# A change to a kernel

A Trainium2 kernel in raw Bass. Each change is traced through the code before it is run; then its result is given, and at the end why.

## The inputs

From the reference program:

~~~python
kernel_name = 'mk_seq_postln_d1_jaxref_r8_6d6125'
~~~

The reference program's inputs, by name, type and shape:

~~~text
L0_attn_x: float32 [16, 512, 128]
L0_attn_w_qkv: float32 [384, 128]
L0_attn_w_proj: float32 [128, 128]
L0_attn_q_norm_w: float32 [8]
L0_attn_k_norm_w: float32 [8]
L0_ffn_w_q: float32 [2048, 128]
L0_ffn_keys: float32 [8, 32, 2, 128]
L0_ffn_expert_down: float32 [1024, 128]
L0_ffn_expert_up: float32 [1024, 128]
L0_ffn_norm_w: float32 [128]
~~~

## The kernel

This version passes the check below. Parts that the changes do not touch are left out, as marked.

~~~python
import concourse.bass as bass
from concourse import mybir
from contextlib import ExitStack
from itertools import islice
class Signal:
    def __init__(self, sem, per_batch, seed=0):
        self.sem, self.per_batch, self.seed = sem, per_batch, seed
    def value(self, b, n):
        assert self.seed + n >= 1 or (isinstance(b, int) and b * self.per_batch + self.seed + n >= 1)
        return b * self.per_batch + (self.seed + n)
def attention_then_peer_layer(nc, x, w_qkv, w_proj, q_norm_w, k_norm_w, w_q, keys, expert_down, expert_up,
                              norm_w, rope_table, out):
    fp32, bf16, fp16, u16, i32 = (
        mybir.dt.float32, mybir.dt.bfloat16, mybir.dt.float16, mybir.dt.uint16, mybir.dt.int32)
    ALU, ACT, AX = mybir.AluOpType, mybir.ActivationFunctionType, mybir.AxisListType
    P = 128
    BATCH, T, D = x.shape
    NT = T // P
    NH, HD = 16, 8
    NPAIR = NH // 2
    SLOTS = 8
    SCALE = float(HD) ** -0.5
    H, NK, TOPK = keys.shape[0], keys.shape[1], 8
    NEXP = expert_down.shape[0]
    NHI = NEXP // P
    NCAND = 20
    SAFE_SCORE = 64.0
    LN_EPS, RMS_EPS = 1e-5, 1e-6
    NEG = -1e30
    KC_AT = [0, 512, 1024, 896]
    PCOLS = 1280
    UNITS = 5 * 2
    NG = NH // 4
    ctx = ExitStack()
    with ctx:
        def sb(name, shape, dt):
            return ctx.enter_context(nc.sbuf_tensor(name, shape, dt))
        def pb(name):
            return ctx.enter_context(nc.psum_tensor(name, [P, 512], fp32))
        def sem(name):
            return ctx.enter_context(nc.semaphore(name))
# ... lines 42 to 89 left out
        fsel = sb("fsel", [P, NT, H, TOPK], fp32)
        psel = sb("psel", [P, 2, H, TOPK], u16)
        gat = sb("gat", [P, 2, H, NCAND, TOPK], fp16)
        qk_r = gat[:, :, :, :, :].rearrange("p a h c k -> p (a h c k)").bitcast(fp32)[:, 0:512]\
            .rearrange("p (s t h d) -> p s t h d", s=2, t=2, h=NH)
        esel = sb("esel", [P, NT, H * TOPK], fp32)
        eint = sb("eint", [P, 2, P], u16)
        elo = sb("elo", [P, 2, P], u16)
        ehi = sb("ehi", [P, 2, P], u16)
        wpart = sb("wpart", [P, 3, 2, P], bf16)
        wrest = sb("wrest", [P, 2, P], fp32)
        onehot = sb("onehot", [P, P, 2, P], bf16)
        hot_hi = sb("hot_hi", [P, NHI, 2 * P], bf16)
        whot = sb("whot", [P, 3, 2, NHI, P], bf16)
        hid = sb("hid", [P, NHI, T], fp32)
        tmp = onehot[:, :, :, :].rearrange("p a b c -> p (a b c)").bitcast(fp32)
        wq_raw = tmp[:, 0:2048].rearrange("p (g d) -> p g d", g=16)
        keys_raw = tmp[:, 2048:2560].rearrange("p (c s d) -> p c s d", c=2, s=2)
        keysT = tmp[:, 2560:3072]
        wqkv_raw = tmp[:, 3072:3456].rearrange("p (g d) -> p g d", g=3)
        wproj_raw = tmp[:, 3456:3584]
        down_raw = tmp[:, 3584:4608].rearrange("p (g d) -> p g d", g=8)
        rope = tmp[:, 4608:4640].rearrange("p (t c d) -> p t c d", t=NT, c=2)
        qkw = tmp[:, 4640:4656].rearrange("p (s d) -> p s d", s=2)
        qkw_sq = tmp[:, 4656:4672].rearrange("p (s d) -> p s d", s=2)
        pair_sq = tmp[:, 4672:4680].rearrange("p (s d) -> p s d", s=2)
# ... lines 116 to 120 left out
        S = [pb("S0"), pb("S1")]
        OV = pb("OV")
        A = pb("A")
        F = [pb("F0"), pb("F1")]
        G = [pb("G0"), pb("G1")]
        def stacked(bank):
            return bank[:, :].bitcast(bf16).rearrange("p (j t) -> p j t", j=NPAIR)
        w_loaded, const_done, zero_done = sem("w_loaded"), sem("const_done"), sem("zero_done")
        set_tr, set_ev, set_mm, set_w = sem("set_tr"), sem("set_ev"), sem("set_mm"), sem("set_w")
        waits_passed = sem("waits_passed")
        ROOT_STEPS = 11
        def signal(name, per_batch, seed=0):
            return Signal(sem(name), per_batch, seed)
# ... lines 134 to 169 left out
        top2_done = signal("top2_done", NT)
        hotc_done = signal("hotc_done", NT)
        gat_done = signal("gat_done", 2 * NT)
        esel_done = signal("esel_done", NT)
        hid_done = signal("hid_done", NHI, 2)
        dec = signal("dec", 4, 4)
        hot_done = signal("hot_done", 3)
        g_ready = signal("g_ready", 8)
        g_free = signal("g_free", 8, 2)
        ffn_ready = signal("ffn_ready", 1)
        ln2 = signal("ln2", 4, 3 * 4)
        root_alone = signal("root_alone", ROOT_STEPS)
        kept = signal("kept", 1, 1)
        out_ready = signal("out_ready", 1)
        seeded = [out_stored, sims_done, hid_done, kept, rot_done, stack_done, exp_done, pv_done, oT_done, ln1, dec, ln2, cand_done, top1_done, g_free]
        peak_ready = signal("peak_ready", NT * NH)
        peak_done = signal("peak_done", NT * NH)
# ... lines 187 to 190 left out
        A_USES = [(f"o{g}", [(o_done, g + 1)]) for g in range(NG)]
        A_USES += [("oTn", [(oTn_done, 1)]), ("proj", [(ln1, 1)])]
        C_USES = [("xT", [(xT_done, 1)])]
# ... lines 194 to 196 left out
        F_USES = [("xn", [(xn_done, 1)])]
# ... lines 198 to 200 left out
        def pass_wait(eng):
            eng.sem_inc(waits_passed, 1)
        def number(uses, use):
            return [name for name, _ in uses].index(use)
        def wait_read(eng, b, uses, i):
            for s, n in uses[i][1]:
                eng.wait_ge(s.sem, s.value(b, n - s.per_batch if i < 0 else n))
        def a_filled(b, use):
            return a_ready.value(b, number(A_USES, use) + 1)
        def wait_a_empty(eng, b, use):
            wait_read(eng, b, A_USES, number(A_USES, use) - 1)
        def bank_c(use):
            return S[number(C_USES, use) % 2]
        def c_filled(b, use):
            return c_ready.value(b, number(C_USES, use) + 1)
        def wait_c_empty(eng, b, use):
            i = number(C_USES, use) - 2
            if i < 0:
                eng.wait_ge(exp_done.sem, exp_done.value(b, 0))
            else:
                wait_read(eng, b, C_USES, i)
        def bank_f(use):
            return F[number(F_USES, use) % 2]
        def f_filled(b, use):
            return f_ready.value(b, number(F_USES, use) + 1)
        def wait_f_empty(eng, b, use):
            wait_read(eng, b, F_USES, number(F_USES, use) - 2)
        SCORES = [[(0, 0, 0)], [(0, 1, 0), (0, 3, 384)], [(0, 2, 0), (1, 2, 256)],
                  [(1, 0, 0)], [(1, 1, 0), (1, 3, 384)]]
        SIMS_UNIT = 4
        SELECTION_STEP = 34
        WEIGHT_STEPS = list(range(1, 9)) + list(range(13, 29))
        block = ctx.enter_context(nc.Block())
        @block.sync
        def _(sp):
            loads = [
                (wq_raw, w_q.rearrange("(g p) d -> p g d", p=P)),
                (keys_raw, keys.rearrange("(c h) k s d -> (h k) c s d", c=2)),
                (wqkv_raw, w_qkv.rearrange("(g p) d -> p g d", p=P)),
                (wproj_raw, w_proj),
                (down_raw, expert_down.rearrange("(g p) d -> p g d", p=P)),
                (up[:, :, :], expert_up.rearrange("(g p) d -> p g d", p=P)),
                (normw[:, :], norm_w.rearrange("(p a) -> p a", a=1)),
                (qkw[:, 0, :], q_norm_w.rearrange("(a n) -> a n", a=1).to_broadcast([P, HD])),
                (qkw[:, 1, :], k_norm_w.rearrange("(a n) -> a n", a=1).to_broadcast([P, HD])),
                (rope[:, :, :, :], rope_table.rearrange("(t p) c d -> p t c d", p=P)),
            ]
            for dst, src in loads:
                sp.dma_start(dst, src).then_inc(w_loaded, 16)
            def load_xa(b):
                sp.dma_start(xa[:, :, :], x[b].rearrange("(t p) d -> p t d", p=P)).then_inc(xa_loaded.sem, 16)
            def load_xr(b):
                sp.dma_start(xr[:, :, :], x[b].rearrange("(t p) d -> p t d", p=P)).then_inc(xr_loaded.sem, 16)
            def store(b):
                sp.wait_ge(out_ready.sem, out_ready.value(b, 1))
                sp.dma_start(out[b].rearrange("(t p) d -> p t d", p=P), r2[:, :, :]).then_inc(out_stored.sem, 16)
            def next_xa(b):
                sp.wait_ge(c_ready.sem, c_filled(b, "xT"))
                load_xa(b + 1)
            def next_xr(b):
                sp.wait_ge(ln1.sem, ln1.value(b, ln1.per_batch))
                load_xr(b + 1)
            load_xa(0)
            load_xr(0)
            next_xa(0)
            for b in (1, 2):
                next_xa(b)
                next_xr(b - 1)
            with sp.Fori(3, BATCH - 1) as b:
                next_xa(b)
                store(b - 3)
                next_xr(b - 1)
            store(BATCH - 4)
            next_xr(BATCH - 2)
            for b in range(BATCH - 3, BATCH):
                store(b)
            sp.wait_ge(out_stored.sem, out_stored.value(BATCH - 1, 16))
        @block.gpsimd
        def _(pool):
# ... lines 280 to 283 left out
            for m in (ident, ident_b):
                pool.affine_select(out=m[:, :], in_=m[:, :], compare_op=ALU.not_equal, fill=1.0, base=0,
                                   pattern=[[-1, P]], channel_multiplier=1).then_inc(const_done, 1)
            pool.affine_select(out=causal[:, :], in_=causal[:, :], compare_op=ALU.is_ge, fill=NEG, base=0,
                               pattern=[[1, P]], channel_multiplier=-1).then_inc(const_done, 1)
            pool.iota(cand_no[:, :, :], pattern=[[1, NCAND], [0, TOPK]], base=0, channel_multiplier=0).then_inc(const_done, 1)
            pool.wait_ge(const_done, 4)
            def rotate(b, half):
                pool.wait_ge(qn_done.sem, qn_done.value(b, half + 1))
                pool.wait_ge(stack_done.sem, stack_done.value(b, half))
                for i in range(2):
                    for dst, tab in ((qk_a, cosw), (qk_u, sinw)):
                        w = tab[:, 2 * half + i].unsqueeze(2).to_broadcast([P, 2, NH, HD])
                        pool.tensor_tensor(dst[:, :, i], qk_n[:, :, i], w, ALU.mult).then_inc(rope_done.sem, 1)
                pool.wait_ge(rope_done.sem, rope_done.value(b, 4 * half + 4))
                a, u, r = (x[:, :, :, :, :].rearrange("p s t h d -> p (s t h) d") for x in (qk_a, qk_u, qk_r))
                pool.tensor_tensor(r[:, :, 0:4], a[:, :, 0:4], u[:, :, 4:8], ALU.subtract).then_inc(rot_done.sem, 1)
                pool.tensor_tensor(r[:, :, 4:8], a[:, :, 4:8], u[:, :, 0:4], ALU.add).then_inc(rot_done.sem, 1)
            def split(b, half):
                st = stack[:, :, :, :, :, :].rearrange("p s t h c d -> p (s t h) c d")
                u, r = (x[:, :, :, :, :].rearrange("p s t h d -> p (s t h) d") for x in (qk_u, qk_r))
                pool.wait_ge(first_done.sem, first_done.value(b, half + 1))
                pool.tensor_tensor(u, r, st[:, :, 2, :], ALU.subtract).then_inc(rest_done.sem, 1)
                pool.wait_ge(second_done.sem, second_done.value(b, half + 1))
                pool.tensor_tensor(st[:, 0:32, 4, :], u[:, 0:32], st[:, 0:32, 5, :], ALU.subtract)
                pool.tensor_tensor(st[:, 32:64, 0, :], u[:, 32:64], st[:, 32:64, 5, :], ALU.subtract)\
                    .then_inc(stack_done.sem, 1)
# ... lines 311 to 330 left out
            def gather(b, t):
                pool.wait_ge(hotc_done.sem, hotc_done.value(b, t + 1))
                g = gat[:, t % 2]
                pool.tensor_tensor(g, g, cande[:, t % 2].unsqueeze(3).to_broadcast([P, H, NCAND, TOPK]), ALU.mult)\
                    .then_inc(gat_done.sem, 1)
                pool.wait_ge(gat_done.sem, gat_done.value(b, 2 * t + 1))
                pool.tensor_tensor(g[:, :, 0:10], g[:, :, 0:10], g[:, :, 10:20], ALU.add)\
                    .then_inc(gat_done.sem, 1)
            def keep_rows(b):
                pool.wait_ge(ln1.sem, ln1.value(b, ln1.per_batch))
                pool.wait_ge(ln2.sem, ln2.value(b, 1 - ln2.per_batch))
                pass_wait(pool)
                pool.tensor_copy(y[:, :, :], y_new[:, :, :]).then_inc(kept.sem, 1)
            def iteration(b, late, older, nxt):
                if late is not None:
                    candidates(late, 0)
# ... lines 347 to 368 left out
        def _(act):
            act.wait_ge(w_loaded, 160)
            spare_in = normw[0:1, 0:1]
            def normed(b):
                act.wait_ge(f_ready.sem, f_filled(b, "xn"))
                bank = bank_f("xn")
                act.activation(xn[:, :], bank[:, :], ACT.Copy, scale=normw[:, 0:1]).then_inc(xn_done.sem, 1)
            def similarities(b, t):
                act.wait_ge(f_ready.sem, f_filled(b, f"sims{t}"))
                act.wait_ge(top1_done.sem, top1_done.value(b, t - 1))
                bank = bank_f(f"sims{t}")
                act.activation(sims[:, t % 2].rearrange("p s h k -> p (s h k)"), bank[:, :], ACT.Copy)\
                    .then_inc(sims_done.sem, 1)
            def hidden(b, c):
                act.wait_ge(f_ready.sem, f_filled(b, f"hid{c}"))
                bank = bank_f(f"hid{c}")
                act.activation(hid[:, c, :], bank[:, :], ACT.Gelu).then_inc(hid_done.sem, 1)
            def taken_qkv(b, t):
                act.wait_ge(c_ready.sem, c_filled(b, f"qkv{t}"))
                bank = bank_c(f"qkv{t}")
                act.wait_ge(rot_done.sem, rot_done.value(b, t // 2 * 2))
                sides = bank[:, 0:2 * D].rearrange("p (s h d) -> p s h d", s=2, h=NH)
                act.activation(qk_a[:, :, t % 2], sides, ACT.Square)
                act.activation(qk_n[:, :, t % 2], sides, ACT.Copy).then_inc(sq_done.sem, 1)
                act.activation(vp[:, t, :, 0:HD], bank[:, 2 * D:3 * D].rearrange("p (h d) -> p h d", h=NH), ACT.Copy)\
                    .then_inc(v_done.sem, 1)
            def first_parts(b, half):
                st = stack[:, :, :, :, :, :].rearrange("p s t h c d -> p (s t h) c d")
                r = qk_r[:, :, :, :, :].rearrange("p s t h d -> p (s t h) d").unsqueeze(2)\
                    .to_broadcast([P, 64, 3, HD])
                act.wait_ge(rot_done.sem, rot_done.value(b, 2 * half + 2))
                act.activation(st[:, 0:32, 0:3, :], r[:, 0:32], ACT.Copy)
                act.activation(st[:, 32:64, 2:5, :], r[:, 32:64], ACT.Copy).then_inc(first_done.sem, 1)
            def second_parts(b, half):
                st = stack[:, :, :, :, :, :].rearrange("p s t h c d -> p (s t h) c d")
                u = qk_u[:, :, :, :, :].rearrange("p s t h d -> p (s t h) d").unsqueeze(2)\
                    .to_broadcast([P, 64, 2, HD])
                act.wait_ge(rest_done.sem, rest_done.value(b, half + 1))
                act.activation(st[:, 0:32, 3:6:2, :], u[:, 0:32], ACT.Copy)
                act.activation(st[:, 32:64, 1:6:4, :], u[:, 32:64], ACT.Copy).then_inc(second_done.sem, 1)
            def transposed(b, t):
                act.wait_ge(c_ready.sem, c_filled(b, f"Q{t}"))
                act.activation(qT[:, :, t * P:(t + 1) * P], stacked(bank_c(f"Q{t}")), ACT.Copy)\
                    .then_inc(qT_done.sem, 1)
                act.wait_ge(c_ready.sem, c_filled(b, f"K{t}"))
                src = stacked(bank_c(f"K{t}"))
                act.activation(kT[0][0:64, :, t * P:(t + 1) * P], src[0:64], ACT.Copy)
                act.activation(kT[1][64:128, :, t * P:(t + 1) * P], src[64:128], ACT.Copy).then_inc(kT_done.sem, 1)
# ... lines 417 to 430 left out
            def attended(b, g):
                act.wait_ge(pv_done.sem, pv_done.value(b, g + 1))
                if g:
                    act.wait_ge(a_ready.sem, a_filled(b, f"o{g - 1}"))
                act.activation(oT, OV[:, :], ACT.Copy).then_inc(oT_done.sem, 1)
            def iteration(b, late, older, nxt):
                for g in range(NG):
                    if b is not None:
# ... lines 439 to 492 left out
            iteration(BATCH - 1, BATCH - 2, BATCH - 3, None)
            iteration(None, BATCH - 1, BATCH - 2, None)
            iteration(None, None, BATCH - 1, None)
        @block.tensor
        def _(pe):
            pe.wait_ge(w_loaded, 160)
            pe.wait_ge(const_done, 4)
            raw = ([wqkv_raw[:, g, :] for g in range(3)] + [wproj_raw] + [down_raw[:, g, :] for g in range(8)]
                   + [keys_raw[:, c, s, :] for s in range(2) for c in range(2)])
            for bank, quad in zip((S[0], S[1], OV, A), range(4)):
                for i in range(4):
                    last = nc.tensor.transpose(bank[:, i * P:(i + 1) * P], raw[4 * quad + i], ident[:, :])
                last.then_inc(set_tr, 1)
            pe.wait_ge(set_ev, 4)
# ... lines 507 to 515 left out
            def transpose_x(b):
                pe.wait_ge(xa_loaded.sem, xa_loaded.value(b, 16))
                wait_c_empty(pe, b, "xT")
                for t in range(NT):
                    last = nc.tensor.transpose(bank_c("xT")[:, t * P:(t + 1) * P], xa[:, t, :], ident[:, :])
                last.then_inc(c_ready.sem, 1)
            def project_qkv(b, t):
                if t == 0:
                    pe.wait_ge(xT_done.sem, xT_done.value(b, 1))
                wait_c_empty(pe, b, f"qkv{t}")
                nc.tensor.matmul(bank_c(f"qkv{t}")[:, 0:3 * D], xT[:, t * P:(t + 1) * P], wqkvT[:, :], start=True, stop=True)\
                    .then_inc(c_ready.sem, 1)
            def transpose_stack(b, t):
                pe.wait_ge(stack_done.sem, stack_done.value(b, t // 2 + 1))
                for side, use in enumerate("QK"):
                    wait_c_empty(pe, b, f"{use}{t}")
                    st = stack[:, side, t % 2].rearrange("p (j h) s d -> p j (h s d)", h=2)
                    for j in range(NPAIR):
                        last = nc.tensor.transpose(stacked(bank_c(f"{use}{t}"))[:, j, :], st[:, j, :], ident_b[:, :])
                    last.then_inc(c_ready.sem, 1)
# ... lines 536 to 586 left out
            def transpose_o(b, g):
                pe.wait_ge(oT_done.sem, oT_done.value(b, g + 1))
                wait_a_empty(pe, b, f"o{g}")
                for t in range(NT):
                    last = nc.tensor.transpose(A[:, t * P:(t + 1) * P], oT[:, t * P:(t + 1) * P], ident[:, :])
                last.then_inc(a_ready.sem, 1)
            def turn_outputs(b):
                pe.wait_ge(o_done.sem, o_done.value(b, NG))
                wait_a_empty(pe, b, "oTn")
                for t in range(NT):
                    last = nc.tensor.transpose(A[:, t * P:(t + 1) * P],
                                               o[:, t].rearrange("p h d -> p (h d)"), ident[:, :])
                last.then_inc(a_ready.sem, 1)
            def project_out(b):
                pe.wait_ge(oTn_done.sem, oTn_done.value(b, 1))
                wait_a_empty(pe, b, "proj")
                for t in range(NT):
                    last = nc.tensor.matmul(A[:, t * P:(t + 1) * P], oTn[:, t * P:(t + 1) * P], wprojT[:, :],
                                            start=True, stop=True)
                last.then_inc(a_ready.sem, 1)
            def project_similarities(b, t):
                bank = bank_f(f"sims{t}")
                wait_f_empty(pe, b, f"sims{t}")
                pe.wait_ge(xn_done.sem, xn_done.value(b, 1))
                nc.tensor.matmul(bank[:, :], xn[:, t * P:(t + 1) * P],
                                 simW[:, :, :, :].rearrange("p s h k -> p (s h k)"), start=True, stop=True)\
                    .then_inc(f_ready.sem, 1)
            def transpose_yi(b):
                bank = bank_f("xn")
                pe.wait_ge(yi_done.sem, yi_done.value(b, 1))
                wait_f_empty(pe, b, "xn")
                for t in range(NT):
                    last = nc.tensor.transpose(bank[:, t * P:(t + 1) * P], yi[:, t, :], ident[:, :])
                last.then_inc(f_ready.sem, 1)
            def hidden_products(b):
                for c in range(NHI):
                    bank = bank_f(f"hid{c}")
                    wait_f_empty(pe, b, f"hid{c}")
                    nc.tensor.matmul(bank[:, :], downT[:, c * P:(c + 1) * P], xn[:, :], start=True, stop=True)\
                        .then_inc(f_ready.sem, 1)
            def transpose_selection(b):
# ... lines 628 to 630 left out
                for pair in range(2):
                    two = slice(2 * pair, 2 * pair + 2)
                    nc.tensor.transpose(bank[:, pair * P:(pair + 1) * P],
                                        esel[:, two, :].rearrange("p t k -> p (t k)"), ident[:, :])
                    last = nc.tensor.transpose(bank[:, (2 + pair) * P:(3 + pair) * P],
                                               fsel[:, two].rearrange("p t h k -> p (t h k)"), ident[:, :])
                last.then_inc(f_ready.sem, 1)
            def weights(b, part):
                chunk, quarter = part // 4, part % 4
                pair, bank = chunk // 4, G[chunk % 2]
                if part % 16 == 0:
                    pe.wait_ge(hot_done.sem, hot_done.value(b, 2 + pair))
                if quarter == 0:
                    pe.wait_ge(g_free.sem, g_free.value(b, chunk - 1))
                for i in range(8 * quarter, 8 * quarter + 8):
                    t = chunk % 4 * 32 + i
                    for w_part in range(3):
                        last = nc.tensor.matmul(bank[:, 16 * i:16 * i + 16], onehot[:, :, pair, t],
                                                whot[:, w_part, :, :, t],
                                                start=(w_part == 0), stop=(w_part == 2))
                if quarter == 3:
                    last.then_inc(g_ready.sem, 1)
            def expert_outputs(b):
                pe.wait_ge(g_free.sem, g_free.value(b, 8))
                batches = min(3, BATCH - b) if isinstance(b, int) else 3
                pe.wait_ge(oT_done.sem, oT_done.value(b, NG * batches))
                for t in range(NT):
# ... lines 658 to 660 left out
                last.then_inc(ffn_ready.sem, 1)
            def iteration(b, late, older, nxt):
                for step in range(NG * UNITS):
                    g, u = step // UNITS, step % UNITS
# ... lines 665 to 724 left out
        def _(dve):
            for s in seeded:
                dve.sem_inc(s.sem, s.seed)
            spare = (SLOTS - 2) * HD
            rows = stack[:, :, :, :, :, :].rearrange("p s t h c d -> p s (t h) (c d)")
            dve.memset(rows[:, 0, :, spare:], 0.0)
            dve.memset(rows[:, 1, :, spare + 3:], 0.0)
            dve.memset(rows[:, 1, :, spare:spare + 3], 1.0)
            dve.memset(kT[0][64:128, :, :], 0.0)
            dve.memset(kT[1][0:64, :, :], 0.0)
            dve.memset(whot[:, :, :, :, :], 0.0)
            dve.memset(vp[:, :, :, HD:HD + 1], 1.0)
            dve.wait_ge(w_loaded, 160)
            for tab, k in ((cosw, 0), (sinw, 1)):
                for s in range(2):
                    for half in range(2):
                        dve.scalar_tensor_tensor(
                            tab[:, :, s, 4 * half:4 * half + 4], rope[:, :, k, :], float(HD) ** 0.5,
                            qkw[:, s, 4 * half:4 * half + 4].unsqueeze(1).to_broadcast([P, NT, 4]),
                            ALU.mult, ALU.mult)
            dve.tensor_tensor(qkw_sq, qkw, qkw, ALU.mult).then_inc(bound_steps, 1)
            dve.wait_ge(bound_steps, 1)
            dve.tensor_tensor(pair_sq, qkw_sq[:, :, 0:4], qkw_sq[:, :, 4:8], ALU.max).then_inc(bound_steps, 1)
            dve.wait_ge(bound_steps, 2)
            dve.tensor_tensor(score_sq, pair_sq[:, 0, :], pair_sq[:, 1, :], ALU.mult).then_inc(bound_steps, 1)
            dve.wait_ge(bound_steps, 3)
            dve.tensor_reduce(most_sq, score_sq, AX.X, ALU.max).then_inc(bound_steps, 1)
            dve.wait_ge(bound_steps, 4)
            dve.tensor_scalar(far[:, :], most_sq, (SAFE_SCORE / (SCALE * HD)) ** 2, None, ALU.is_gt)\
# ... lines 754 to 763 left out
            dve.tensor_copy(simW[:, :, :, :].rearrange("p s h k -> p (s h k)"), G[0][:, :]).then_inc(set_w, 1)
            def inverse_root(x, y, t, steps, b, n, beside=()):
                los = iter(beside)
                def step(instruction):
                    instruction.then_inc(steps.sem, 1)
                    for lo in islice(los, 1):
                        one_hot(lo)
# ... lines 771 to 781 left out
                dve.wait_ge(steps.sem, steps.value(b, n + ROOT_STEPS))
            def normalise(b, half, older=None, beside=()):
                n = half * (1 + ROOT_STEPS)
                groups = lambda a: a[:, :, :, :, :].rearrange("p s t h d -> p (s t h) d")
                dve.wait_ge(sq_done.sem, sq_done.value(b, 2 * half + 2))
                dve.tensor_reduce(qk_ms[:, 0:64], groups(qk_a), AX.X, ALU.add).then_inc(ms_done.sem, 1)
                dve.wait_ge(ms_done.sem, ms_done.value(b, half + 1))
                dve.tensor_scalar(qk_ms[:, 0:64], qk_ms[:, 0:64], HD * RMS_EPS, None, ALU.add)\
                    .then_inc(qroot.sem, 1)
                dve.wait_ge(qroot.sem, qroot.value(b, n + 1))
                cols = 64
                if older is not None:
                    dve.wait_ge(ln2.sem, ln2.value(older, 4))
                    cols = 64 + NT
                inverse_root(qk_ms[:, 0:cols], qk_rs[:, 0:cols], qk_t[:, 0:cols], qroot, b, n + 1, beside)
                dve.tensor_tensor(groups(qk_n), groups(qk_n), qk_rs[:, 0:64].unsqueeze(2).to_broadcast([P, 64, HD]),
                                  ALU.mult).then_inc(qn_done.sem, 1)
            def shift_by_maxima(b):
                for n in range(NT * NH):
# ... lines 801 to 807 left out
                for t in range(NT):
# ... lines 809 to 811 left out
                    first, second, third = (shift[:, :, SLOTS - 2, i] for i in range(3))
                    dve.tensor_scalar(first, peak[:, t, :], -1.0, None, ALU.mult).then_inc(shift_steps.sem, 1)
                    dve.wait_ge(shift_steps.sem, shift_steps.value(b, 2 + 4 * t))
                    dve.scalar_tensor_tensor(peak_rest[:, t, :], peak[:, t, :], -1.0, first, ALU.mult,
                                             ALU.subtract).then_inc(shift_steps.sem, 1)
                    dve.wait_ge(shift_steps.sem, shift_steps.value(b, 3 + 4 * t))
                    dve.tensor_copy(second, peak_rest[:, t, :]).then_inc(shift_steps.sem, 1)
# ... lines 819 to 824 left out
            def normalise_o(b, g):
                if g == 0:
                    dve.wait_ge(out_stored.sem, out_stored.value(b, -32))
                dve.wait_ge(a_ready.sem, a_filled(b, f"o{g}"))
                heads = A[:, :].rearrange("p (t h c) -> p t h c", t=NT, h=4)
                dve.reciprocal(rden[:, :, :], heads[:, :, :, HD]).then_inc(rden_done.sem, 1)
                dve.wait_ge(rden_done.sem, rden_done.value(b, g + 1))
                dve.tensor_tensor(o[:, :, 4 * g:4 * g + 4, :], heads[:, :, :, 0:HD],
                                  rden[:, :, :].unsqueeze(3).to_broadcast([P, NT, 4, HD]), ALU.mult)\
                    .then_inc(o_done.sem, 1)
            def moments(src, i, steps, b):
# ... lines 836 to 844 left out
                dve.wait_ge(steps.sem, steps.value(b, 3))
            def norm1(b, beside=()):
                dve.wait_ge(a_ready.sem, a_filled(b, "proj"))
                dve.wait_ge(xr_loaded.sem, xr_loaded.value(b, 16))
                dve.tensor_tensor(r1[:, :, :].rearrange("p t d -> p (t d)"), A[:, :],
                                  xr[:, :, :].rearrange("p t d -> p (t d)"), ALU.add).then_inc(ln1.sem, 1)
                moments(r1, 0, ln1, b)
                dve.tensor_scalar(var[:, 0, :], mv[0][:, :, 1], LN_EPS, None, ALU.add)
                dve.tensor_scalar(var[:, 1, :], mv[0][:, :, 1], 1.0 + RMS_EPS, RMS_EPS * LN_EPS,
                                  ALU.mult, ALU.add).then_inc(ln1.sem, 1)
                dve.wait_ge(ln1.sem, ln1.value(b, 4))
                inverse_root(var[:, :, :], rs[:, :, :], rs_t[:, :, :], ln1, b, 4, beside)
                for t in range(NT):
                    last = dve.tensor_scalar(yi[:, t, :], r1[:, t, :], mv[0][:, t, 0:1], rs[:, 1, t:t + 1],
                                             ALU.subtract, ALU.mult)
                last.then_inc(yi_done.sem, 1)
            def norm1_rows(b):
                dve.wait_ge(kept.sem, kept.value(b, 0))
                for t in range(NT):
                    last = dve.tensor_scalar(y_new[:, t, :], r1[:, t, :], mv[0][:, t, 0:1], rs[:, 0, t:t + 1],
                                             ALU.subtract, ALU.mult)
                last.then_inc(ln1.sem, 1)
            def norm2(b):
                dve.wait_ge(ffn_ready.sem, ffn_ready.value(b, 1))
                dve.wait_ge(out_stored.sem, out_stored.value(b, 0))
                dve.wait_ge(kept.sem, kept.value(b, 1))
                dve.tensor_tensor(r2[:, :, :].rearrange("p t d -> p (t d)"), OV[:, :],
                                  y[:, :, :].rearrange("p t d -> p (t d)"), ALU.add).then_inc(ln2.sem, 1)
                moments(r2, 1, ln2, b)
                dve.tensor_scalar(qk_ms[:, 64:64 + NT], mv[1][:, :, 1], LN_EPS, None, ALU.add)\
                    .then_inc(ln2.sem, 1)
            def norm2_root(b):
                dve.wait_ge(ln2.sem, ln2.value(b, 4))
                inverse_root(qk_ms[:, 64:64 + NT], qk_rs[:, 64:64 + NT], qk_t[:, 64:64 + NT], root_alone,
                             b - (BATCH - 3), 0)
            def norm2_rows(b):
                for t in range(NT):
                    last = dve.tensor_scalar(r2[:, t, :], r2[:, t, :], mv[1][:, t, 0:1],
                                             qk_rs[:, 64 + t:65 + t], ALU.subtract, ALU.mult)
                last.then_inc(out_ready.sem, 1)
            def top_keys(b, t):
                dve.wait_ge(sims_done.sem, sims_done.value(b, t + 1))
                pass_wait(dve)
                for s in range(2):
                    for h in range(H):
                        last = dve.max(out=topv[:, t, s, h, :], in_=sims[:, t % 2, s, h, :])
                last.then_inc(topv_done.sem, 1)
                dve.wait_ge(topv_done.sem, topv_done.value(b, t + 1))
                pass_wait(dve)
                for s in range(2):
                    for h in range(H):
                        last = dve.max_index(topi[:, t, s, h, :], topv[:, t, s, h, :], sims[:, t % 2, s, h, :])
                last.then_inc(top1_done.sem, 1)
            def top_pairs(b, t):
                if t == 0 and not (isinstance(b, int) and b + 1 >= BATCH):
                    dve.wait_ge(stack_done.sem, stack_done.value(b + 1, 2))
                dve.wait_ge(cand_done.sem, cand_done.value(b, t + 1))
                pass_wait(dve)
                for h in range(H):
                    last = dve.max(out=fsel[:, t, h, :], in_=candv[:, t % 2, h, :])
                last.then_inc(fsel_done.sem, 1)
                dve.wait_ge(fsel_done.sem, fsel_done.value(b, t + 1))
                pass_wait(dve)
                for h in range(H):
                    last = dve.max_index(psel[:, t % 2, h, :], fsel[:, t, h, :], candv[:, t % 2, h, :])
                last.then_inc(top2_done.sem, 1)
                dve.wait_ge(top2_done.sem, top2_done.value(b, t + 1))
                dims = [P, H, NCAND, TOPK]
                dve.tensor_tensor(gat[:, t % 2], psel[:, t % 2].unsqueeze(2).to_broadcast(dims),
                                  cand_no[:, :, :].unsqueeze(1).to_broadcast(dims), ALU.is_equal)\
                    .then_inc(hotc_done.sem, 1)
            def selected(b, t):
                dve.wait_ge(gat_done.sem, gat_done.value(b, 2 * t + 2))
                dve.tensor_reduce(esel[:, t, :].rearrange("p (h k) -> p h k", h=H),
                                  gat[:, t % 2, :, 0:10, :].rearrange("p h c k -> p h k c"), AX.X, ALU.add).then_inc(esel_done.sem, 1)
            def decode(b):
                bank = bank_f("sel")
                flat = lambda a: a.rearrange("p a t -> p (a t)")
                e, w = bank[:, 0:2 * P], bank[:, 2 * P:4 * P]
                w0, w1, w2 = (flat(wpart[:, i]) for i in range(3))
                dve.wait_ge(f_ready.sem, f_filled(b, "sel"))
                dve.tensor_copy(flat(eint[:, :, :]), e)
                dve.tensor_scalar(w0, w, 0.0, None, ALU.max).then_inc(dec.sem, 1)
                dve.wait_ge(dec.sem, dec.value(b, 1))
                dve.tensor_scalar(flat(elo[:, :, :]), flat(eint[:, :, :]), P - 1, None, ALU.bitwise_and)
                dve.tensor_scalar(flat(ehi[:, :, :]), flat(eint[:, :, :]), NEXP - P, None, ALU.bitwise_and)
                dve.scalar_tensor_tensor(flat(wrest[:, :, :]), w, 0.0, w0, ALU.max, ALU.subtract)\
                    .then_inc(dec.sem, 1)
                dve.wait_ge(dec.sem, dec.value(b, 2))
                dve.tensor_copy(w1, flat(wrest[:, :, :])).then_inc(dec.sem, 1)
                dve.wait_ge(dec.sem, dec.value(b, 3))
                dve.tensor_tensor(w2, flat(wrest[:, :, :]), w1, ALU.subtract).then_inc(dec.sem, 1)
            def one_hot(lo):
                dve.tensor_scalar(onehot[:, lo, :, :], elo[:, :, :], float(lo), None, ALU.is_equal)
            def one_hots(los):
                for lo in los:
                    one_hot(lo)
            def hi_one_hots(b):
                for hi in range(NHI):
                    last = dve.tensor_scalar(hot_hi[:, hi, :], ehi[:, :, :].rearrange("p a t -> p (a t)"),
                                             float(hi * P), None, ALU.is_equal)
                last.then_inc(hot_done.sem, 1)
            def weighted_one_hots(b, pair):
                dve.wait_ge(dec.sem, dec.value(b, 4))
                dve.wait_ge(hot_done.sem, hot_done.value(b, 1))
                if pair == 1:
                    dve.wait_ge(g_ready.sem, g_ready.value(b, 4))
                for part in range(3):
                    for i in range(2):
                        rows = slice(64 * i, 64 * i + 64)
                        w = wpart[rows, part, pair, :].unsqueeze(1).to_broadcast([64, NHI, P])
                        last = dve.tensor_tensor(whot[rows, part, i], hot_hi[rows, :, pair * P:pair * P + P], w,
                                                 ALU.mult)
                last.then_inc(hot_done.sem, 1)
            def apply_weights(b, chunk):
                if chunk == 0:
                    dve.wait_ge(hid_done.sem, hid_done.value(b, NHI))
                dve.wait_ge(g_ready.sem, g_ready.value(b, chunk + 1))
                pair, t0 = chunk // 4, chunk % 4 * 32
                h = hid[:, :, :].rearrange("p c (a s t) -> p a s c t", a=2, s=2)[:, pair, :, :, t0:t0 + 32]
                g = G[chunk % 2][:, :].rearrange("p (t s c) -> p s c t", s=2, c=NHI)
                dve.tensor_tensor(h, g, h, ALU.mult).then_inc(g_free.sem, 1)
            def iteration(b, late, older, oldest, nxt):
                if oldest is not None:
                    norm2_rows(oldest)
                if late is not None:
                    norm1_rows(late)
                if older is not None:
                    apply_weights(older, 2)
                if late is not None:
                    top_pairs(late, 0)
                    top_keys(late, 2)
                if older is not None:
                    apply_weights(older, 3)
                    weighted_one_hots(older, 1)
                if late is not None:
                    top_pairs(late, 1)
                    selected(late, 0)
                    top_keys(late, 3)
                if b is not None:
                    normalise_o(b, 0)
                if older is not None:
                    apply_weights(older, 4)
                if late is not None:
                    top_pairs(late, 2)
# ... lines 990 to 997 left out
                if older is not None:
                    apply_weights(older, 6)
                if late is not None:
                    selected(late, 3)
                if older is not None:
                    apply_weights(older, 7)
                if late is not None:
                    decode(late)
                hot = (lambda first, last: range(first, last)) if late is not None else (lambda first, last: ())
                one_hots(hot(0, 20))
                if b is not None:
                    normalise_o(b, 2)
                one_hots(hot(20, 34))
                if b is not None:
                    normalise_o(b, 3)
                one_hots(hot(34, 46))
                if nxt is not None:
                    normalise(nxt, 0, beside=hot(46, 56))
                else:
                    one_hots(hot(46, 56))
                if b is not None:
                    norm1(b, beside=hot(56, 66))
                else:
                    one_hots(hot(56, 66))
                one_hots(hot(66, 72))
                if older is not None:
                    norm2(older)
                if nxt is not None:
                    normalise(nxt, 1, older, beside=hot(72, 82))
                else:
                    one_hots(hot(72, 82))
                    if older is not None:
                        norm2_root(older)
                one_hots(hot(82, P))
                if late is not None:
                    hi_one_hots(late)
                    weighted_one_hots(late, 0)
                if b is not None:
                    top_keys(b, 0)
                if late is not None:
                    apply_weights(late, 0)
                if b is not None:
                    top_keys(b, 1)
                if late is not None:
# ... lines 1042 to 1055 left out
_INS = ["L0_attn_x", "L0_attn_w_qkv", "L0_attn_w_proj", "L0_attn_q_norm_w", "L0_attn_k_norm_w", "L0_ffn_w_q",
        "L0_ffn_keys", "L0_ffn_expert_down", "L0_ffn_expert_up", "L0_ffn_norm_w"]
def rope_constants(seq_len, head_dim, theta):
    import numpy as np
    freqs = theta ** (-np.arange(0, head_dim, 2, dtype=np.float32) / head_dim)
    ang = np.arange(seq_len, dtype=np.float32)[:, None] * freqs.astype(np.float32)[None, :]
    return np.stack([np.cos(ang), np.sin(ang)], axis=1).astype(np.float32)
def kernel(**inputs):
# ... lines 1064 to 1070 left out
    args = [nc.dram_tensor(n, a.shape, mybir.dt.from_np(a.dtype), kind="ExternalInput").ap()
            for n, a in arrays.items()]
    out = nc.dram_tensor("out", inputs["L0_attn_x"].shape, mybir.dt.float32, kind="ExternalOutput").ap()
# ... lines 1074 to 1076 left out
~~~

## The check

Each version is built for the chip and then run in the instruction-level simulator with its race detector on. The run must end, and the outputs must be finite and agree with the reference within bounds. A version can fail by a data race, a semaphore race, a deadlock, NaN or inf, wrong values, a read of memory that it has not written, or a refusal by the build. The simulator fills memory that was never written with NaN and refuses most reads of bytes that still belong to an earlier tile. The race detector takes semaphore waits and drains, with what follows from them, as order. Queue order serves between TensorE's matmuls and transposes, except in the row-tile case below; on another engine it does not order a compute instruction's write after an earlier compute instruction's read, whatever the distance. It also counts as data races, when nothing orders them, two engines on one PSUM bank and 32-partition quadrant, reads included; two matmuls from different row tiles of one tiling mode into one bank and quadrant; and two Pool instructions in which different Q7 cores both read or both write the same 16 partitions, the cores being counted from each operand's start partition. A wait on an engine's compute instruction covers its earlier compute instructions. Most reads of SBUF or PSUM bytes last written under another tensor's name are refused, padding included.

## Change 1, to the kernel above

~~~diff
--- before.py
+++ after.py
@@ -93,16 +93,19 @@
         qk_r = gat[:, :, :, :, :].rearrange("p a h c k -> p (a h c k)").bitcast(fp32)[:, 0:512]\
             .rearrange("p (s t h d) -> p s t h d", s=2, t=2, h=NH)
         esel = sb("esel", [P, NT, H * TOPK], fp32)
-        eint = sb("eint", [P, 2, P], u16)
-        elo = sb("elo", [P, 2, P], u16)
-        ehi = sb("ehi", [P, 2, P], u16)
-        wpart = sb("wpart", [P, 3, 2, P], bf16)
-        wrest = sb("wrest", [P, 2, P], fp32)
-        onehot = sb("onehot", [P, P, 2, P], bf16)
-        hot_hi = sb("hot_hi", [P, NHI, 2 * P], bf16)
-        whot = sb("whot", [P, 3, 2, NHI, P], bf16)
+        elo = esel[:, :, :].rearrange("p t k -> p (t k)").bitcast(u16).rearrange("p (a t c) -> p a t c", a=2, c=2)
+        ehi = sb("ehi", [P, 2, P, 2], u16)
+        wpart = sb("wpart", [P, 3, 2, P, 2], bf16)
+        lo_no = sb("lo_no", [P, P], u16)
+        hi_no = sb("hi_no", [P, 2 * NHI], u16)
+        onehot = sb("onehot", [P, 2, P, P], bf16)
+        hot_hi = sb("hot_hi", [P, P // 2, 2 * NHI], bf16)
+        hi_flat = hot_hi[:, :, :].rearrange("p t c -> p (t c)")
+        eint = hi_flat.bitcast(u16)[:, 0:512].rearrange("p (a t c) -> p a t c", a=2, c=2)
+        wrest = hi_flat.bitcast(fp32)[:, 256:512].rearrange("p (a t) -> p a t", a=2)
+        whot = sb("whot", [P, P, 3, 2 * NHI], bf16)
         hid = sb("hid", [P, NHI, T], fp32)
-        tmp = onehot[:, :, :, :].rearrange("p a b c -> p (a b c)").bitcast(fp32)
+        tmp = onehot[:, :, :, :].rearrange("p a t c -> p (a t c)").bitcast(fp32)
         wq_raw = tmp[:, 0:2048].rearrange("p (g d) -> p g d", g=16)
         keys_raw = tmp[:, 2048:2560].rearrange("p (c s d) -> p c s d", c=2, s=2)
         keysT = tmp[:, 2560:3072]
@@ -173,7 +176,8 @@
         esel_done = signal("esel_done", NT)
         hid_done = signal("hid_done", NHI, 2)
         dec = signal("dec", 4, 4)
-        hot_done = signal("hot_done", 3)
+        hi_done = signal("hi_done", 4)
+        hot_done = signal("hot_done", 4)
         g_ready = signal("g_ready", 8)
         g_free = signal("g_free", 8, 2)
         ffn_ready = signal("ffn_ready", 1)
@@ -287,7 +291,14 @@
             pool.affine_select(out=causal[:, :], in_=causal[:, :], compare_op=ALU.is_ge, fill=NEG, base=0,
                                pattern=[[1, P]], channel_multiplier=-1).then_inc(const_done, 1)
             pool.iota(cand_no[:, :, :], pattern=[[1, NCAND], [0, TOPK]], base=0, channel_multiplier=0).then_inc(const_done, 1)
-            pool.wait_ge(const_done, 4)
+            pool.iota(lo_no[:, :], pattern=[[1, P]], base=0, channel_multiplier=0).then_inc(const_done, 1)
+            for i in range(2):
+                rows, own, other = slice(64 * i, 64 * i + 64), slice(NHI * i, NHI * i + NHI), slice(NHI - NHI * i, 2 * NHI - NHI * i)
+                pool.wait_ge(const_done, 5 + 2 * i)
+                pool.iota(hi_no[rows, own], pattern=[[P, NHI]], base=0, channel_multiplier=0).then_inc(const_done, 1)
+                pool.wait_ge(const_done, 6 + 2 * i)
+                pool.iota(hi_no[rows, other], pattern=[[0, NHI]], base=NEXP, channel_multiplier=0).then_inc(const_done, 1)
+            pool.wait_ge(const_done, 9)
             def rotate(b, half):
                 pool.wait_ge(qn_done.sem, qn_done.value(b, half + 1))
                 pool.wait_ge(stack_done.sem, stack_done.value(b, half))
@@ -496,7 +507,7 @@
         @block.tensor
         def _(pe):
             pe.wait_ge(w_loaded, 160)
-            pe.wait_ge(const_done, 4)
+            pe.wait_ge(const_done, 9)
             raw = ([wqkv_raw[:, g, :] for g in range(3)] + [wproj_raw] + [down_raw[:, g, :] for g in range(8)]
                    + [keys_raw[:, c, s, :] for s in range(2) for c in range(2)])
             for bank, quad in zip((S[0], S[1], OV, A), range(4)):
@@ -638,15 +649,15 @@
             def weights(b, part):
                 chunk, quarter = part // 4, part % 4
                 pair, bank = chunk // 4, G[chunk % 2]
-                if part % 16 == 0:
-                    pe.wait_ge(hot_done.sem, hot_done.value(b, 2 + pair))
+                if part % 8 == 0:
+                    pe.wait_ge(hot_done.sem, hot_done.value(b, part // 8 + 1))
                 if quarter == 0:
                     pe.wait_ge(g_free.sem, g_free.value(b, chunk - 1))
                 for i in range(8 * quarter, 8 * quarter + 8):
                     t = chunk % 4 * 32 + i
                     for w_part in range(3):
-                        last = nc.tensor.matmul(bank[:, 16 * i:16 * i + 16], onehot[:, :, pair, t],
-                                                whot[:, w_part, :, :, t],
+                        last = nc.tensor.matmul(bank[:, 16 * i:16 * i + 16], onehot[:, pair, t, :],
+                                                whot[:, t, w_part, :],
                                                 start=(w_part == 0), stop=(w_part == 2))
                 if quarter == 3:
                     last.then_inc(g_ready.sem, 1)
@@ -732,7 +743,6 @@
             dve.memset(rows[:, 1, :, spare:spare + 3], 1.0)
             dve.memset(kT[0][64:128, :, :], 0.0)
             dve.memset(kT[1][0:64, :, :], 0.0)
-            dve.memset(whot[:, :, :, :, :], 0.0)
             dve.memset(vp[:, :, :, HD:HD + 1], 1.0)
             dve.wait_ge(w_loaded, 160)
             for tab, k in ((cosw, 0), (sinw, 1)):
@@ -919,42 +929,53 @@
                                   gat[:, t % 2, :, 0:10, :].rearrange("p h c k -> p h k c"), AX.X, ALU.add).then_inc(esel_done.sem, 1)
             def decode(b):
                 bank = bank_f("sel")
-                flat = lambda a: a.rearrange("p a t -> p (a t)")
-                e, w = bank[:, 0:2 * P], bank[:, 2 * P:4 * P]
-                w0, w1, w2 = (flat(wpart[:, i]) for i in range(3))
+                n = 2 * P
+                twice = lambda a: a.unsqueeze(2).to_broadcast([P, n, 2])
+                pairs = lambda a: a.rearrange("p a t c -> p (a t) c")
+                flat = lambda a: a.rearrange("p a t c -> p (a t c)")
+                e, w = bank[:, 0:n], bank[:, n:2 * n]
+                w0, w1, w2 = (pairs(wpart[:, i]) for i in range(3))
+                rest = wrest[:, :, :].rearrange("p a t -> p (a t)")
                 dve.wait_ge(f_ready.sem, f_filled(b, "sel"))
-                dve.tensor_copy(flat(eint[:, :, :]), e)
-                dve.tensor_scalar(w0, w, 0.0, None, ALU.max).then_inc(dec.sem, 1)
+                dve.tensor_copy(pairs(eint[:, :, :, :]), twice(e))
+                dve.tensor_scalar(w0, twice(w), 0.0, None, ALU.max).then_inc(dec.sem, 1)
                 dve.wait_ge(dec.sem, dec.value(b, 1))
-                dve.tensor_scalar(flat(elo[:, :, :]), flat(eint[:, :, :]), P - 1, None, ALU.bitwise_and)
-                dve.tensor_scalar(flat(ehi[:, :, :]), flat(eint[:, :, :]), NEXP - P, None, ALU.bitwise_and)
-                dve.scalar_tensor_tensor(flat(wrest[:, :, :]), w, 0.0, w0, ALU.max, ALU.subtract)\
+                dve.tensor_scalar(flat(elo[:, :, :, :]), flat(eint[:, :, :, :]), P - 1, None, ALU.bitwise_and)
+                dve.tensor_scalar(flat(ehi[:, :, :, :]), flat(eint[:, :, :, :]), NEXP - P, None, ALU.bitwise_and)
+                dve.scalar_tensor_tensor(rest, w, 0.0, w0[:, :, 0], ALU.max, ALU.subtract)\
                     .then_inc(dec.sem, 1)
                 dve.wait_ge(dec.sem, dec.value(b, 2))
-                dve.tensor_copy(w1, flat(wrest[:, :, :])).then_inc(dec.sem, 1)
+                dve.tensor_copy(w1, twice(rest)).then_inc(dec.sem, 1)
                 dve.wait_ge(dec.sem, dec.value(b, 3))
-                dve.tensor_tensor(w2, flat(wrest[:, :, :]), w1, ALU.subtract).then_inc(dec.sem, 1)
-            def one_hot(lo):
-                dve.tensor_scalar(onehot[:, lo, :, :], elo[:, :, :], float(lo), None, ALU.is_equal)
-            def one_hots(los):
-                for lo in los:
-                    one_hot(lo)
-            def hi_one_hots(b):
-                for hi in range(NHI):
-                    last = dve.tensor_scalar(hot_hi[:, hi, :], ehi[:, :, :].rearrange("p a t -> p (a t)"),
-                                             float(hi * P), None, ALU.is_equal)
-                last.then_inc(hot_done.sem, 1)
-            def weighted_one_hots(b, pair):
-                dve.wait_ge(dec.sem, dec.value(b, 4))
-                dve.wait_ge(hot_done.sem, hot_done.value(b, 1))
-                if pair == 1:
-                    dve.wait_ge(g_ready.sem, g_ready.value(b, 4))
+                dve.tensor_tensor(w2, twice(rest), w1, ALU.subtract).then_inc(dec.sem, 1)
+            def one_hot(n):
+                pair, t = n // 16, n % 16 * 8
+                dims = [P, 8, P // 2, 2]
+                lo = lo_no[:, :].rearrange("p (c i) -> p c i", i=2).unsqueeze(1).to_broadcast(dims)
+                e = elo[:, pair, t:t + 8, :].unsqueeze(2).to_broadcast(dims)
+                dve.tensor_tensor(onehot[:, pair, t:t + 8, :].rearrange("p t (c i) -> p t c i", i=2), lo, e,
+                                  ALU.is_equal)
+            def one_hots(ns):
+                for n in ns:
+                    one_hot(n)
+            def weighted_one_hots(b, quarter):
+                pair, t0 = quarter // 2, quarter % 2 * 64
+                dims = [P, 64, NHI, 2]
+                if quarter == 0:
+                    dve.wait_ge(dec.sem, dec.value(b, 4))
+                else:
+                    dve.wait_ge(hot_done.sem, hot_done.value(b, quarter))
+                hi = hi_no[:, :].rearrange("p (c i) -> p c i", i=2).unsqueeze(1).to_broadcast(dims)
+                hot = hot_hi[:, :, :].rearrange("p t (c i) -> p t c i", i=2)
+                dve.tensor_tensor(hot, hi, ehi[:, pair, t0:t0 + 64].unsqueeze(2).to_broadcast(dims),
+                                  ALU.is_equal).then_inc(hi_done.sem, 1)
+                dve.wait_ge(hi_done.sem, hi_done.value(b, quarter + 1))
+                if quarter >= 2:
+                    dve.wait_ge(g_ready.sem, g_ready.value(b, 2 * quarter - 2))
                 for part in range(3):
-                    for i in range(2):
-                        rows = slice(64 * i, 64 * i + 64)
-                        w = wpart[rows, part, pair, :].unsqueeze(1).to_broadcast([64, NHI, P])
-                        last = dve.tensor_tensor(whot[rows, part, i], hot_hi[rows, :, pair * P:pair * P + P], w,
-                                                 ALU.mult)
+                    last = dve.tensor_tensor(whot[:, t0:t0 + 64, part, :].rearrange("p t (c i) -> p t c i", i=2), hot,
+                                             wpart[:, part, pair, t0:t0 + 64].unsqueeze(2).to_broadcast(dims),
+                                             ALU.mult)
                 last.then_inc(hot_done.sem, 1)
             def apply_weights(b, chunk):
                 if chunk == 0:
@@ -970,13 +991,14 @@
                 if late is not None:
                     norm1_rows(late)
                 if older is not None:
+                    weighted_one_hots(older, 2)
                     apply_weights(older, 2)
                 if late is not None:
                     top_pairs(late, 0)
                     top_keys(late, 2)
                 if older is not None:
                     apply_weights(older, 3)
-                    weighted_one_hots(older, 1)
+                    weighted_one_hots(older, 3)
                 if late is not None:
                     top_pairs(late, 1)
                     selected(late, 0)
@@ -1004,34 +1026,34 @@
                 if late is not None:
                     decode(late)
                 hot = (lambda first, last: range(first, last)) if late is not None else (lambda first, last: ())
-                one_hots(hot(0, 20))
+                one_hots(hot(0, 5))
                 if b is not None:
                     normalise_o(b, 2)
-                one_hots(hot(20, 34))
+                one_hots(hot(5, 9))
                 if b is not None:
                     normalise_o(b, 3)
-                one_hots(hot(34, 46))
-                if nxt is not None:
-                    normalise(nxt, 0, beside=hot(46, 56))
+                one_hots(hot(9, 12))
+                if nxt is not None:
+                    normalise(nxt, 0, beside=hot(12, 14))
                 else:
-                    one_hots(hot(46, 56))
-                if b is not None:
-                    norm1(b, beside=hot(56, 66))
+                    one_hots(hot(12, 14))
+                if b is not None:
+                    norm1(b, beside=hot(14, 16))
                 else:
-                    one_hots(hot(56, 66))
-                one_hots(hot(66, 72))
+                    one_hots(hot(14, 16))
+                one_hots(hot(16, 18))
                 if older is not None:
                     norm2(older)
                 if nxt is not None:
-                    normalise(nxt, 1, older, beside=hot(72, 82))
+                    normalise(nxt, 1, older, beside=hot(18, 20))
                 else:
-                    one_hots(hot(72, 82))
+                    one_hots(hot(18, 20))
                     if older is not None:
                         norm2_root(older)
-                one_hots(hot(82, P))
-                if late is not None:
-                    hi_one_hots(late)
+                one_hots(hot(20, 32))
+                if late is not None:
                     weighted_one_hots(late, 0)
+                    weighted_one_hots(late, 1)
                 if b is not None:
                     top_keys(b, 0)
                 if late is not None:
~~~

### Trace

1. Hunks in order.
 - Buffers: `elo` becomes a u16 view of `esel`. `eint` and `wrest` become views of `hot_hi` (now [P,64,16]). `ehi` and `wpart` gain a last dim of 2. `lo_no` and `hi_no` are new. `onehot` is now [P,2,P,P] and `whot` [P,P,3,16].
 - Semaphores: new `hi_done` (4 per batch); `hot_done` goes from 3 to 4.
 - Pool: five more iotas on `const_done`, which ends at 9. PE waits for 9.
 - PE `weights`: a `hot_done` wait every 8 parts, and new operand slices.
 - DVE: the memset of `whot` is gone; `decode`, `one_hot` and `weighted_one_hots(b, quarter)` are rewritten; `hi_one_hots` is removed; the call positions change.

2. Sizes. The transposes of `esel[:, two, :]` give 2·H·TOPK = 128, so H = 8. `keys_raw` gives (H/2)·NK = 128, so NK = 32. `down_raw` with g=8 gives NEXP = 1024 and NHI = 8. `esel` holds 4·64 fp32 = 1024 B = 512 u16 = 2·128·2, so `elo` fits exactly. `hot_hi` is 1024 bf16 = 2048 B; `eint` takes bytes 0..1023 and `wrest` fp32 256..511, bytes 1024..2047, disjoint. `onehot` stays at 64 KiB, so `tmp` keeps its columns, and `whot` stays at 12288 B. The changed buffers total 8192 B before (512·3+1536+1024+4096, `onehot` and `whot` aside) and 6432 B after. Space shrinks.

3. Pool constants. The printed increments before the change are two `ident` selects, `causal` and `cand_no`: 4, matching the old wait. `lo_no` makes 5. For i=0: wait 5, iota to 6, wait 6, iota to 7. For i=1: wait 7, iota to 8, wait 8, iota to 9. Could two cores write the same partitions? Rows 64..127 start at 64, so under the check's counting core 0 serves 64..79, which core 4 served in `lo_no`. Each iota is preceded by a wait for all earlier increments, and `pool.wait_ge(const_done, 9)` separates later work. The Trainium skill's GPSIMD page asks for such a semaphore wait where a Pool instruction reads partitions that a different core wrote in the preceding Pool instruction; for two writes, as here, the rule is the check's.

4. Contents of `hi_no`. i=0: own columns 0..7 = 0,128..896, other 8..15 = 1024. i=1: own 8..15, other `slice(0, 8)`. All 128 rows and 16 columns are written. `ehi` is at most 896, so 1024 never matches. Does DVE see these writes? Before `decode`, DVE passes `cand_done` and `gat_done` waits, raised by Pool instructions after the wait for 9. Ordered.

5. `decode`. It waits for `f_filled(b, "sel")`. `eint` and `w0` are written from PSUM broadcasts [P,256,2]; VectorE reads PSUM, and the outputs are in SBUF. After `dec` 1, `elo` and `ehi` are written, and `rest` is formed from `w` and `w0[:, :, 0]`, both [P,256]. Only `w` is in PSUM there. After `dec` 2 and 3, `w1` and `w2` follow. Every RAW pair has a wait. The interior of `transpose_selection` is partly left out, but its printed last transpose raises `f_ready` after both `esel` reads, so writing `elo` over `esel` is ordered.

6. Can `selected` of the next batch overwrite `elo` before `one_hot` has read it? DVE queue order alone would not order that write. `selected(late, 0)` waits for `gat_done`, Pool's `gather` waits for `hotc_done`, and that is raised in `top_pairs`, issued after all one_hots of the previous batch. A wait on an engine's compute instruction covers its earlier compute instructions, so the chain closes it. Every `esel` byte is rewritten as fp32 before PE reads it, under the same tensor name.

7. Can `eint` and `wrest` clobber `hot_hi` while it is in use? Quarter 3 of `older` is the last reader and raises `hot_done` 4. PE part 24 waits for it, chunk 6 then raises `g_ready` 7, and `apply_weights(older, 6)` waits for that before `decode(late)`. In the other direction, quarter 0 waits for `dec` 4, after the last read of `wrest` and `eint`. Quarters 2 and 3 of a batch run in the next iteration before its `decode`, so `ehi` and `wpart` still hold their values.

8. `one_hot`. n=0: pair 0, t 0..7. n=15: t 120..127. n=16: pair 1, t 0. n=31: pair 1, t 120. The operands are [P,8,64,2] with three free dims, as in the `gat` comparison, all from partition 0. `lo_no` at 2c+i is compared with `elo[..., t, i]`, whose two copies are equal. The ranges 0-5-9-12-14-16-18-20-32 cover all 32. `inverse_root` is partly left out; its printed `step` takes one entry, and two entries need two of 11 steps. PE's old reads of `onehot` are covered by `apply_weights(older, 7)` waiting for `g_ready` 8. The setup's use of `tmp` lies before long wait chains.

9. `weighted_one_hots`. Quarter 0: t0=0, pair 0; 1: t0=64; 2: pair 1, t0=0; 3: pair 1, t0=64. `hi_done` reaches 4b+q+1 and is awaited before the multiplies. Quarter q≥1 waits for `hot_done` 4b+q before reusing `hot_hi`. Quarter 2 overwrites `whot` t 0..63, last read by chunks 0 and 1, and waits for `g_ready` 2. Quarter 3 overwrites t 64..127 and waits for 4, chunks 2 and 3. Quarters 0 and 1 of the next batch come after `g_ready` 8. All 16 columns, three parts and 128 rows of a quarter are written, with zeros where `hi_no` is 1024. The removed memset is therefore not needed.

10. PE. Parts 0, 8, 16, 24 wait for `hot_done` 1, 2, 3, 4, matching chunks 0-1, 2-3, 4-5, 6-7 and the quarters. The moving operand is [P,16] in (s,c) order, as the rearrange of `g` expects; the stationary one is [P,128].

11. Deadlock? Quarters 0 and 1 precede `apply_weights(late, 0)`. Quarter 2 needs chunks 0 and 1. Quarter 3 needs chunk 3, which needs only `hot_done` 2 and apply 1, both earlier; `apply_weights(older, 3)` has already awaited it. Chunk 4 needs `hot_done` 3 and apply 2, chunk 6 needs `hot_done` 4 and apply 4; DVE issues quarter 3 before apply 4. No cycle in the printed lines. `iteration` is partly left out, but its `weights` steps are not altered. The last iteration with only `older` runs quarters 2 and 3 too.

12. Weighing: no fault is found. The riskiest access is `elo` written over `esel`, closed one way by `dve.wait_ge(f_ready.sem, f_filled(b, "sel"))` and the other by the `gat_done` wait in `selected`. The hidden lines leave a small doubt about other waits on `const_done`. The forecast is that the version passes.

Verdict before the run: it passes the check (chance of passing: 88 in 100).

### Result

The version passed the check. It also gave the right result on a Trainium2 chip.

## Why change 1 passed

A near version failed with a data race:

~~~text
RaceCondition: Serialization hazard (Pool instruction with Q7 core 4 writing SBUF partitions 64-79 then Pool instruction with Q7 core 0 writing SBUF partitions 64-79): the earlier instruction is Pool instruction #13 and engine Pool is only synchronized with Pool instructions through #7 when the current instruction issues; two Q7 cores both reading, or both writing, the same 16 SBUF partitions at the same time can corrupt data and hang the Pool engine (seen on trn2 hardware). Make the Pool engine wait for the earlier instruction's completion before it issues the current one.
Earlier instruction:
[cut]
~~~

From that version to this one:

~~~diff
--- before.py
+++ after.py
@@ -295,5 +295,7 @@
             for i in range(2):
                 rows, own, other = slice(64 * i, 64 * i + 64), slice(NHI * i, NHI * i + NHI), slice(NHI - NHI * i, 2 * NHI - NHI * i)
+                pool.wait_ge(const_done, 5 + 2 * i)
                 pool.iota(hi_no[rows, own], pattern=[[P, NHI]], base=0, channel_multiplier=0).then_inc(const_done, 1)
+                pool.wait_ge(const_done, 6 + 2 * i)
                 pool.iota(hi_no[rows, other], pattern=[[0, NHI]], base=NEXP, channel_multiplier=0).then_inc(const_done, 1)
             pool.wait_ge(const_done, 9)
@@ -962,4 +964,6 @@
                 if quarter == 0:
                     dve.wait_ge(dec.sem, dec.value(b, 4))
+                else:
+                    dve.wait_ge(hot_done.sem, hot_done.value(b, quarter))
                 hi = hi_no[:, :].rearrange("p (c i) -> p c i", i=2).unsqueeze(1).to_broadcast(dims)
                 hot = hot_hi[:, :, :].rearrange("p t (c i) -> p t c i", i=2)
~~~

The easiest place to break is the writing of `hi_no`. The check counts Q7 cores from an operand's start partition. An iota on `lo_no[:, :]` starts at 0, so core 4 writes partitions 64-79. An iota on `hi_no[rows, own]` with `i = 1` starts at 64, so core 0 writes those same partitions. Both are Pool instructions, and queue order does not keep the cores apart. In this version `pool.wait_ge(const_done, 5 + 2 * i)` is 7 at `i = 1`, after all seven earlier counted increments, so every full-width Pool write has completed.

The near version lacks the waits for 5, 6, 7 and 8. Its message reports core 4 then core 0 writing partitions 64-79, with the earlier instruction #13 and Pool synchronized only through #7. The message as cut does not name #13's operand; `lo_no` is likely, being the last full-width write before the halves. The rule comes from the message and the stated check; the GPSIMD page of the Trainium skill adds that consecutive Pool instructions are no barrier between cores.

The second differing line, `dve.wait_ge(hot_done.sem, hot_done.value(b, quarter))`, orders the rewrite of `hot_hi` after the preceding quarter's multiplies have read it. The message says nothing about it; its absence alone was not run.

The trace in hindsight. The forecast was right. Step 3 decided it: core 0 against core 4 on 64..79, closed by the waits on `const_done`. Step 9 names the `hot_done` wait before `hot_hi` is reused.

Step 3 has one false phrase: "Each iota is preceded by a wait for all earlier increments". Only the four `hi_no` iotas are. `cand_no` and `lo_no` follow `causal` with no wait printed between; all three start at partition 0, so their cores match.

Step 8's "long wait chains" for `tmp` is a guess. Step 11's "The last iteration with only `older` runs quarters 2 and 3 too" rests on the left-out DVE calls. The simulator pass settles both doubts for the check, and the chip run gave the right result.

To carry over. When a change adds Pool compute instructions that start at a partition other than that of earlier ones, count the Q7 cores from each operand's start and look for a wait on the earlier completion before the start moves. When a scratch buffer is reused per quarter on VectorE, look for a wait that covers its previous readers.
